# A change to a kernel

A Trainium2 kernel in raw Bass. Each change is traced through the code before it is run; then its result is given, and at the end why.

## The inputs

From the reference program:

~~~python
kernel_name = 'mk_cond_seq_d2_seqx_r4_787b85'
~~~

The reference program's inputs, by name, type and shape:

~~~text
x: float32 [2, 1024, 288]
cond_1152: float32 [2, 288]
L0_cond_W_qkv: float32 [288, 864]
L0_cond_b_qkv: float32 [864]
L0_cond_W_proj: float32 [288, 288]
L0_cond_b_proj: float32 [288]
L0_cond_W_fc1: float32 [288, 1152]
L0_cond_b_fc1: float32 [1152]
L0_cond_W_fc2: float32 [1152, 288]
L0_cond_b_fc2: float32 [288]
L0_cond_W_ada: float32 [288, 1728]
L0_cond_b_ada: float32 [1728]
L1_cond_w_adaln: float32 [288, 1728]
L1_cond_b_adaln: float32 [1728]
L1_cond_w_qkv: float32 [288, 864]
L1_cond_b_qkv: float32 [864]
L1_cond_w_proj: float32 [288, 288]
L1_cond_b_proj: float32 [288]
L1_cond_w_gate: float32 [288, 4]
L1_cond_w1: float32 [4, 288, 1152]
L1_cond_b1: float32 [4, 1152]
L1_cond_w2: float32 [4, 1152, 288]
L1_cond_b2: float32 [4, 288]
~~~

## The kernel

This version passes the check below. Parts that the changes do not touch are left out, as marked.

~~~python
from contextlib import ExitStack
import concourse.bass as bass
from concourse import mybir
ACT = mybir.ActivationFunctionType
ALU = mybir.AluOpType
AX_X = mybir.AxisListType.X
F32 = mybir.dt.float32
F32R = mybir.dt.float32r
BF16 = mybir.dt.bfloat16
ds = bass.ds
P = 128
B, SEQ, C, H = 2, 1024, 288, 16
D = C // H
FF = 4 * C
E = 4
TOKENS = B * SEQ
TILES = TOKENS // P
FULL = C // P
REST = C - FULL * P
KC = FULL + 1
NF = FF // P
BLK = 512
TPB = BLK // P
# ... lines 24 to 29 stand in the diff
GROUPS = B * GPB
KT = SEQ // P
PARTS = ((0, 0), (1, 0), (0, 1))
I32 = mybir.dt.int32
# ... lines 34 to 37 left out
TOP_K = 2
EBLOCKS = TOP_K * TOKENS // EBLK + E - 1
DEAD_BLOCKS = EBLOCKS - TOP_K * TOKENS // EBLK
# ... lines 41 to 45 left out
W_LO = slice(REST, 2 * REST)
H_LO = slice(2 * REST, STACK)
# ... lines 48 to 52 left out
Q_TERMS, K_TERMS = (0, 0, 1), (0, 1, 0)
ROWS = len(Q_TERMS) * D
LANES = P // 2
PAIRS = HG // 2
# ... lines 57 to 74 left out
def row(ap, n):
    return ap.rearrange("(o c) -> o c", o=1).broadcast_to([n, ap.shape[0]])
def scopes(nc, ctx, stage, extra=()):
    def sb(name, shape, dt):
        return ctx.enter_context(nc.sbuf_tensor(f"{stage}_{name}", shape, dt))
    def banks(name, n, width=1):
        shape = [P, 512] if width == 1 else [P, width, 512]
        return [ctx.enter_context(nc.psum_tensor(f"{stage}_{name}{i}", shape, F32)) for i in range(n)]
    sems = list(extra)
    @ctx.callback
    def _():
        nc.clear_and_free_semaphores(sems)
        nc.all_engine_barrier()
    def sem(name):
# ... lines 89 to 94 stand in the diff
AW = 6 * C // NA
MOD_PARTS = (0, 1, 3, 4)
def ada_rows(nc, ps, sc, w, j, n):
    r = CK + 1 if j == 0 else CK
    return nc.tensor.matmul(ps[32 * n:32 * n + B, 0:AW], sc[0:r, j, :], w[0:r, j, n * AW:(n + 1) * AW],
                            start=(j == 0), stop=(j == NK - 1), tile_position=(0, 32 * n))
def ada_columns(nc, T, psT, arow, n):
    for j, (c0, r) in enumerate(CHUNK):
        at = slice((j * 4 + n) * B, (j * 4 + n + 1) * B)
        a0 = MOD_PARTS[n] * C + c0
        if j < FULL:
            last = nc.tensor.transpose(psT[0:P, at], arow[:, a0:a0 + P], T.ident[0:B, 0:B])
            continue
        for m in range(len(PARTS)):
            last = nc.tensor.matmul(psT[m * REST:(m + 1) * REST, at], arow[:, a0:a0 + REST], T.ident[0:B, 0:B],
                                    start=True, stop=True, tile_position=(0, m * REST))
    return last
def ada_modulation(nc, T, l, psT):
    for j, (_, r) in enumerate(CHUNK):
        last = nc.vector.tensor_tensor(T.mod[l][0:r, :, j], psT[0:r, j * 4 * B:(j + 1) * 4 * B].rearrange(
            "p (n b) -> p n b", n=4), T.plus[0:r], ALU.add)
# ... lines 116 to 119 left out
class FirstNorm:
# ... lines 121 to 136 left out
    def variance(self, nc, dve):
# ... lines 138 to 142 left out
        nc.vector.tensor_scalar(self.veps[:], self.mv[:, :, 1], EPS, None, ALU.add).then_inc(self.var_ready, 1)
# ... lines 144 to 157 left out
def modulation(nc, T, x, cond, W):
    with ExitStack() as ctx:
        sb, banks, sem = scopes(nc, ctx, "ada")
# ... lines 161 to 164 left out
        arow = sb("ada_rows0", [B, 6 * C], F32)
# ... lines 166 to 182 left out
        rows_ready = sem("rows_ready")
        rows_out = sem("rows_out")
# ... lines 185 to 190 left out
        def _(sp):
# ... lines 192 to 198 left out
            sp.dma_start(T.X[:, TPB:TILES, 0:C], tiles[:, TPB:TILES, :]).then_inc(T.x_rest_in, 16)
            sp.wait_ge(w_qkv_in, 16 * CHUNK_LOADS)
        @block.gpsimd
        def _(pool):
            nc.gpsimd.memset(T.ident[:], 0.0).then_inc(ident0, 1)
# ... lines 204 to 218 left out
            nc.gpsimd.tensor_copy(T.sel_parts[:], both[:]).then_inc(sel_ready, 1)
            pool.wait_ge(sel_ready, 4)
        @block.scalar
        def _(act):
# ... lines 223 to 225 left out
            act.wait_ge(rows_ready, 1)
            for n in range(NA // 2, NA):
                nc.scalar.activation(arow[:, n * AW:(n + 1) * AW], ps[32 * n:32 * n + B, 0:AW], ACT.Copy
                                     ).then_inc(rows_out, 1)
            F.root(nc, act)
            F.apply(nc, act, T.X)
            for n, (part, b) in enumerate(gates):
                act.wait_ge(gate_ready, n + 1)
                nc.scalar.activation(T.gate[0][:, part // 3, b, :], psG[n][:, 0:C], ACT.Copy).then_inc(gate_out, 1)
        @block.vector
        def _(dve):
# ... lines 237 to 248 left out
            dve.wait_ge(rows_ready, 1)
            for n in range(NA // 2):
                nc.vector.tensor_copy(arow[:, n * AW:(n + 1) * AW], ps[32 * n:32 * n + B, 0:AW]).then_inc(rows_out, 1)
# ... lines 252 to 256 left out
        def _(pe):
# ... lines 258 to 263 left out
            last.then_inc(rows_ready, 1)
            pe.wait_ge(rows_out, NA)
# ... lines 266 to 272 left out
def wait_alone(eng, sem, value, passed):
    eng.wait_ge(sem, value)
    eng.sem_inc(passed, 1)
class Steps:
    def __init__(self, sem):
        self.sem, self.n = sem, 0
# ... lines 279 to 302 left out
def norm_variance(nc, dve, N, X, i):
    for t in range(TPB):
        last = nc.vector.bn_stats(N.stats[:, t, :], X[:, ds(i * TPB + t, 1), 0:C].rearrange("p o c -> p (o c)"))
# ... lines 306 to 308 left out
        last = nc.vector.bn_aggr(N.mv[:, t, :], N.stats[:, t, :])
    last.then_inc(N.steps, 1)
    dve.wait_ge(N.steps, i * 3 + 2)
    nc.vector.tensor_scalar(N.veps[:], N.mv[:, :, 1], EPS, None, ALU.add).then_inc(N.var_ready, 1)
# ... lines 313 to 323 left out
        last = nc.scalar.activation(N.xn[:, t, :], x, ACT.Identity, scale=N.rstd[:, t:t + 1], bias=N.shift[:, t:t + 1])
    last.then_inc(N.xn_ready, 1)
def norm_transposes(nc, pe, N, T, psT, i, xn=None):
# ... lines 327 to 342 left out
def norm_modulate(nc, act, N, mod, which, psT, b, hT, i):
    def high(j):
        act.wait_ge(N.h_ready, (i + 1) * KC + j + 1)
        nc.scalar.activation(hT(*part_places(j)[0]), N.h[0:CHUNK[j][1], j, :], ACT.Copy).then_inc(N.hi_ready, 1)
    for j, (_, r) in enumerate(CHUNK):
# ... lines 348 to 358 left out
        (hi, _), (lo, rows) = part_places(j)
# ... lines 360 to 364 left out
def split_high(nc, w, f32, whi):
    for j, (_, r) in enumerate(CHUNK):
        hi = HI + j if j < FULL else STK
        nc.scalar.activation(w[0:r, hi, :], f32[0:r, j, :], ACT.Copy).then_inc(whi, 1)
# ... lines 369 to 392 left out
        self.nc, self.T, self.pieces, self.raw, self.wparts = nc, T, pieces, raw, wparts
# ... lines 394 to 413 left out
        nc, T, raw, n = self.nc, self.T, self.raw, self.next
# ... lines 415 to 424 left out
        at, lo = (W_LO, 0) if strips else (slice(0, P), 1)
# ... lines 426 to 447 left out
def qkv_stage(nc, T, l, W, pieces, later=None):
    with ExitStack() as ctx:
        sb, banks, sem = scopes(nc, ctx, f"qkv{l}")
# ... lines 451 to 461 left out
        psV = banks("v", 2)
# ... lines 463 to 497 left out
        def _(pool):
# ... lines 499 to 505 left out
            nc.gpsimd.memset(T.KS0[:].bitcast(F32), 1.0).then_inc(v_filled, 1)
# ... lines 507 to 517 left out
        def _(act):
            act.sem_inc(N.h_ready, KC)
            for c in range(QK_CHUNKS):
                act.sem_inc(stored[c], 16 * stores[c])
            act.sem_inc(N.std_ready, 1)
# ... lines 523 to 540 left out
        def _(dve):
            dve.sem_inc(v_out, 2)
            dve.sem_inc(N.parts_ready, KC)
            dve.sem_inc(N.steps, 3)
            dve.sem_inc(N.var_ready, 1)
            dve.sem_inc(N.shift_ready, 1)
# ... lines 547 to 551 left out
            def body(i, more):
                if more:
                    norm_variance(nc, dve, N, T.X, i + 1)
                for c in range(QK_CHUNKS):
                    r = chunk_rows(c)
                    dve.wait_ge(high_ready, i * QK_CHUNKS + c + 1)
                    nc.vector.scalar_tensor_tensor(out=parts[c][0:r, 1, :], in0=psQ[c % QK_BANKS][0:r, :],
                                                   scalar=bqk[0:r, c:c + 1], in1=parts[c][0:r, 0, :].bitcast(F32),
                                                   op0=ALU.add, op1=ALU.subtract
# ... lines 561 to 564 left out
                for t in range(TPB):
# ... lines 566 to 568 left out
                    nc.vector.tensor_tensor(dst, psV[t % 2][:, 0:C].rearrange("p (g j d) -> p g j d", g=GPB, j=HG),
                                            bv[:].rearrange("p (g j d) -> p g j d", g=GPB, j=HG),
                                            ALU.add).then_inc(v_out, 1)
                    if more and t == 2:
                        norm_low(nc, dve, N, hT_of(i + 1), i + 1)
            over_blocks(dve, body)
        @block.tensor
# ... lines 576 to 582 stand in the diff
                for c in range(QK_CHUNKS):
                    r = chunk_rows(c)
                    c0 = c * CHUNK_HEADS * D
                    if c >= QK_BANKS:
                        pe.wait_ge(low_ready, i * QK_CHUNKS + c - QK_BANKS + 1)
                    for n, (ws, hs, rows) in enumerate(PASSES):
                        if c == 0 and n % len(PARTS) == 0:
                            pe.wait_ge(N.parts_ready, (i + 1) * KC + n // len(PARTS) + 1)
                        last = nc.tensor.matmul(psQ[c % QK_BANKS][0:r, :], w[0:rows, ws, c0:c0 + r], hT[0:rows, hs, at:at + BLK],
# ... lines 592 to 595 left out
                for t in range(TPB):
                    pe.wait_ge(v_out, i * TPB + t + 1)
                    for n, (ws, hs, rows) in enumerate(PASSES):
                        last = nc.tensor.matmul(psV[t % 2][:, 0:C], hT[0:rows, hs, at + t * P:at + (t + 1) * P],
# ... lines 600 to 605 left out
UNITS = HG * TPB
PER_STEP = UNITS // KT
AHEAD = 6
TURN_LEAD, COPY_LAG, RECIP_LAG, SPREAD_LAG = 3, 1, 4, 7
def unit_at(q):
    span, n = divmod(q, UNITS)
    i, p, t = 1 - n % 2, n // 2 // TPB, n // 2 % TPB
    return span // HALVES, span % HALVES, i, p, t
def units_of(st):
    first = UNITS + AHEAD + PER_STEP * st
# ... lines 616 to 620 left out
    span, rest = divmod(st + TURN_LEAD, KT)
    return span if rest == 0 and 0 < span < SPANS else None
def span_behind(st, lag):
    span, rest = divmod(st - lag, KT)
    return span - 1 if rest == 0 and span > 0 else None
def ring_counts():
    n, maxima, turned, divided = 0, {}, {}, {}
    for q in range(UNITS + AHEAD):
        n += 1
        if q == UNITS - 1:
            maxima[0] = n
        if q == UNITS + 1:
            n += 1
            turned[0] = n
    for st in range(STEPS):
        for q in units_of(st):
            n += 1
            if q % UNITS == UNITS - 1:
                maxima[q // UNITS] = n
# ... lines 640 to 647 left out
def attention_stage(nc, T, l, W, pieces):
    with ExitStack() as ctx:
        early = l == 0
        sb, banks, sem = scopes(nc, ctx, f"att{l}", T.stored + ([T.x_rest_in, T.ada_in] if early else []))
        QS = [T.QS0] + [sb(f"QS{s}", [P, HALVES, PAIRS, BLK], F32R) for s in range(1, SLOTS)]
        KS = [T.KS0] + [sb(f"KS{s}", [P, PAIRS, SEQ], F32R) for s in range(1, SLOTS)]
        PR = [sb(f"probs{s}", [P, HG, BLK], F32) for s in range(2)]
        negm = [sb(f"neg_max{half}", [P, UNITS], F32) for half in range(HALVES)]
        mrow = sb("neg_max_rows", [UNITS, 2, P], F32R)
        OZ = [sb(f"OZ{s}", [P, BLK], F32) for s in range(HALVES)]
        sums = [sb(f"sums{s}", [P, HG * BLK // P], F32) for s in range(HALVES)]
# ... lines 659 to 665 stand in the diff
        else:
            wgate = sb("w_gate_rows", [P, C, E], F32)
            G = sb("router_rows", [P, B, C, E], F32)
            prod = sb("router_products", [P, C, E], F32)
        psS = banks("scores", 3)
        psM = banks("for_max", 2, 2)
        psO = banks("out", 1)[0]
# ... lines 673 to 678 left out
        ring_ready = sem("ring_ready")
        ring_read = sem("ring_read")
# ... lines 681 to 687 left out
        last_inverse = sem("last_inverted")
# ... lines 689 to 692 left out
        rows_ready = sem("rows_ready")
        rows_out = sem("rows_out")
        cols_ready = sem("cols_ready")
        cols_out = sem("cols_out")
# ... lines 697 to 702 stand in the diff
        ROWS_AT, COLUMNS_AT, MOD_AT = (1, 3, 5), 8, 13
        maxima, turned, divided = ring_counts()
        def score_bank(st, n):
            if st < TAIL or n < 3:
                return psS[(HG * min(st, TAIL) + n) % 3][:]
            return psM[st % 2][:, 1, :]
        block = ctx.enter_context(nc.Block())
        @block.sync
        def _(sp):
            def store_max(span):
                g, half = divmod(span, HALVES)
                sp.wait_ge(ring_read, turned[span])
                for i in range(2):
                    for e in range(2):
                        at = i * LANES + ROWS + e
                        sp.dma_start(QS[g % SLOTS][at:at + 1, half, :, :].bitcast(F32),
                                     mrow[i * UNITS // 2:(i + 1) * UNITS // 2, e, :].bitcast(F32)
                                     ).then_inc(m_loaded[half], 16)
            def turn_sums(span):
                g, half = divmod(span, HALVES)
                rows = slice(D, P, 32)
# ... lines 724 to 728 left out
                for e in range(2):
                    sp.dma_start(RR[half][slice(D + e, P, 32), :].bitcast(F32), inv[half][:, e, :].bitcast(F32)
                                 ).then_inc(inv_in[half], 16)
            if early:
                sp.wait_ge(rows_out, NA)
                sp.dma_start(T.ada_scr, arow[:, 0:6 * C]).then_inc(row_stored, 16)
                sp.wait_ge(row_stored, 16)
                for dst, part in spread_rows:
                    src = T.ada_scr[:, part * C:(part + 1) * C].rearrange("(o b) c -> o b c", o=1)
                    sp.dma_start(dst, src.broadcast_to([P, B, C])).then_inc(wide_in, 16)
# ... lines 739 to 753 left out
        def _(pool):
# ... lines 755 to 819 left out
            for g in range(1, GROUPS):
# ... lines 821 to 825 left out
                if g == SLOTS - 1:
                    if early:
                        pool.wait_ge(wide_in, 16 * len(spread_rows))
                        nc.gpsimd.tensor_scalar(T.mrow[:, 1], T.mrow[:, 1], 1.0, None, ALU.add).then_inc(plus_added, 1)
                    pool.wait_ge(wp_in, 16 * (H + 1))
                    for b in reversed(range(B)):
                        nc.gpsimd.tensor_tensor(T.wp[:, b, :, 0:C], T.wp[:, 0, :, 0:C],
                                                T.gate[l][:, 0, b:b + 1, :].broadcast_to([P, GPB, C]), ALU.mult
# ... lines 834 to 837 left out
            if early:
# ... lines 839 to 841 left out
        @block.scalar
        def _(act):
            def finish(span):
                act.wait_ge(pv_done, (span + 1) * KT)
# ... lines 846 to 856 stand in the diff
                if st >= 2:
                    act.wait_ge(pv_done, st - 1)
                for n, j in enumerate(head_order(st)):
                    act.wait_ge(scores_ready, HG * st + n + 1)
                    nc.scalar.activation(PR[st % 2][:, j, :], score_bank(st, n), ACT.Exp, scale=SCALE
# ... lines 862 to 866 left out
        def _(dve):
            ring = 0
            def reduce(q):
                nonlocal ring
                g, half, i, p, t = unit_at(q)
                c = i * UNITS // 2 + p * TPB + t
                dve.wait_ge(ring_ready, ring + 1)
                nc.vector.tensor_reduce(negm[half][:, c:c + 1], psM[ring % 2][:].rearrange("p a n -> p (a n)"),
                                        AX_X, ALU.max, negate=True).then_inc(ring_read, 1)
# ... lines 876 to 882 stand in the diff
                nc.vector.tensor_copy(mrow[:, 0, :], turn).then_inc(mhi_ready, 1)
                dve.wait_ge(mhi_ready, span + 1)
                last = nc.vector.tensor_tensor(mrow[:, 1, :], turn, mrow[:, 0, :].bitcast(F32), ALU.subtract)
                last.then_inc(ring_read, 1)
                ring += 1
# ... lines 888 to 896 left out
            def divide(span):
                nonlocal ring
                g, half = divmod(span, HALVES)
                dve.wait_ge(ring_ready, ring + 1)
                nc.vector.tensor_tensor(T.O[:, g, half * BLK:(half + 1) * BLK], OZ[half][:], psM[ring % 2][:, 0, :],
                                        ALU.mult).then_inc(ring_read, 1)
                ring += 1
            def last_divide(span):
                g, half = divmod(span, HALVES)
                dve.wait_ge(ring_ready, ring + 1)
                nc.vector.reciprocal(last[:], psM[ring % 2][:, 0, :]).then_inc(last_inverse, 1)
# ... lines 908 to 915 stand in the diff
                    dve.wait_ge(cols_ready, 1)
                    ada_modulation(nc, T, 1, psC).then_inc(cols_out, 1)
            for st in range(STEPS):
                for q in units_of(st):
                    reduce(q)
# ... lines 921 to 928 left out
        def _(pe):
            ring = 0
            def ring_free():
                if ring >= 2:
                    pe.wait_ge(ring_read, ring - 1)
            def max_half(q, keys):
                nonlocal ring
                g, half, i, p, t = unit_at(q)
                s = g % SLOTS
                if keys == 0:
                    if q % (HALVES * UNITS) == 0 and g:
                        pe.wait_ge(loaded[s], ((g - (0 if s else SLOTS)) // SLOTS + 1) * LOADS)
                    ring_free()
                rows = slice(i * LANES, i * LANES + ROWS)
                last = nc.tensor.matmul(psM[ring % 2][:, keys, :], QS[s][rows, half, p, t * P:(t + 1) * P],
                                        KS[s][rows, p, keys * BLK:(keys + 1) * BLK], start=True, stop=True)
                if keys == 1:
                    last.then_inc(ring_ready, 1)
# ... lines 947 to 955 stand in the diff
                nonlocal ring
                g, half = divmod(span, HALVES)
                pe.wait_ge(inv_in[half], 32 * g + 32)
                ring_free()
                nc.tensor.matmul(psM[ring % 2][:, 0, :], T.sel_parts[:], RR[half][:], start=True, stop=True
                                 ).then_inc(ring_ready, 1)
                ring += 1
            def score(st, n):
# ... lines 964 to 973 left out
                elif st == TAIL:
                    pe.wait_ge(ring_read, maxima[SPANS - 1])
                elif st >= TAIL + 2:
                    pe.wait_ge(exp_done, HG * (st - 1))
                rows = slice(i * LANES, i * LANES + ROWS + 2)
# ... lines 979 to 981 left out
            def weigh(st, n0, n1):
# ... lines 983 to 988 left out
                for j in range(HG):
                    last = nc.tensor.matmul(psO[32 * j:32 * j + 32, n0:n1], T.V[:, g, k, 32 * j:32 * j + 32],
                                            PR[st % 2][:, j, n0:n1], start=(k == 0 and n0 == 0),
# ... lines 992 to 1000 stand in the diff
                if q in ROWS_AT:
                    for n in range(NA):
                        last = ada_rows(nc, psA, T.sc, T.w_ada, ROWS_AT.index(q), n)
                    if q == ROWS_AT[-1]:
                        last.then_inc(rows_ready, 1)
                if COLUMNS_AT <= q < COLUMNS_AT + 4:
                    if q == COLUMNS_AT:
                        pe.wait_ge(rows_out, NA)
                    last = ada_columns(nc, T, psC, arow, q - COLUMNS_AT)
# ... lines 1010 to 1022 stand in the diff
                cut = BLK // 2 if units and plain and st and (st - 1) % KT else 0
                score(st, 0)
                if units:
                    max_half(units[0], 0)
                score(st, 1)
                if units:
                    max_half(units[0], 1)
# ... lines 1030 to 1032 left out
                if units:
                    max_half(units[1], 0)
                score(st, 3)
                if units:
                    max_half(units[1], 1)
                if st:
                    weigh(st - 1, cut, BLK)
                if (span := span_turned(st)) is not None:
                    turn(span)
                if (span := span_behind(st, SPREAD_LAG)) is not None:
                    spread(span)
            weigh(STEPS - 1, 0, BLK)
            pe.wait_ge(oz_ready, SPANS)
# ... lines 1046 to 1057 stand in the diff
        raw = [sb(f"w_f32{n}", [P, FF], F32) for n in range(2)]
        raw_in = [sem(f"raw_in{n}") for n in range(2)]
        hi_split = sem("hi_split")
        piece_split = sem("piece_split")
# ... lines 1062 to 1109 left out
        def _(act):
            act.sem_inc(N.h_ready, KC)
# ... lines 1112 to 1122 left out
        def _(dve):
            dve.sem_inc(N.parts_ready, KC)
            def update(i):
                for t in range(TPB):
                    dve.wait_ge(proj_ready, i * TPB + t + 1)
                    x = T.X[:, ds(i * TPB + t, 1), 0:C].rearrange("p o c -> p (o c)")
                    nc.vector.tensor_tensor(x, psP[t][:, 0:C], x, ALU.add).then_inc(added, 1)
# ... lines 1130 to 1133 left out
            def body(i, before, more):
                if more:
                    update(i + 1)
                norm_low(nc, dve, N, lambda slot, rows: T.hT[rows, slot, ds(i * BLK, BLK)], i)
            over_inner_blocks(dve, body)
        @block.tensor
        def _(pe):
            pe.sem_inc(N.xt_ready, KC)
            def project(i):
                b, half = divmod(i, HALVES)
                for t in range(TPB):
                    if i:
                        pe.wait_ge(added, (i - 1) * TPB + t + 1)
                    at = half * BLK + t * P
                    for g in range(GPB):
                        last = nc.tensor.matmul(psP[t][:, 0:C], T.O[:, b * GPB + g, at:at + P], T.wp[:, b, g, 0:C],
                                                start=(g == 0), stop=(g == GPB - 1))
                    last.then_inc(proj_ready, 1)
            project(0)
# ... lines 1153 to 1159 stand in the diff
        RING = 3
        LAG = 2
        w1, w2, b1, b2 = T.w1, T.w2, T.b1, T.b2
        taken = 0
        def in_O(name, shape, dt):
            nonlocal taken
# ... lines 1166 to 1169 left out
        g32 = [in_O(f"gelu{n}", [P, BLK], F32) for n in range(RING)]
        upd = in_O("update", [P, TPB, C], F32)
        gb2 = in_O("gated_b2", [P, B, C], F32)
        hp = [sb(f"hidden_parts{n}", [P, 2, BLK], F32R) for n in range(RING)]
# ... lines 1174 to 1176 left out
        psH = banks("hidden", RING)
        psY = banks("y", YB)
# ... lines 1179 to 1193 left out
        def _(sp):
            load_w_qkv(sp, T, following, next_in)
            sp.wait_ge(blank_ready, 1)
            for t in range(ETILES):
                sp.dma_start(T.slots.rearrange("(k t p) r -> t p k r", t=ETILES, p=P)[t],
                             blank[:, t:t + 1, :].broadcast_to([P, SLOT_ROWS // EBLK, ROW])).then_inc(blank_out, 16)
# ... lines 1200 to 1216 left out
        def _(act):
            for k in range(NBLK * NF):
                act.wait_ge(h_ready, k + 1)
                if k >= RING:
                    act.wait_ge(parts_ready, k - RING + 1)
# ... lines 1222 to 1226 left out
        def _(dve):
# ... lines 1228 to 1237 left out
            def add(i):
# ... lines 1239 to 1241 left out
                nc.vector.tensor_tensor(x, x, upd[:], ALU.add).then_inc(updated, 1)
            for k in range(NBLK * NF):
                i, f = divmod(k, NF)
                dve.wait_ge(gelu_ready, k + 1)
                if k >= RING:
                    dve.wait_ge(used, k - RING + 1)
                nc.vector.tensor_copy(hp[k % RING][:, 0, :], g32[k % RING][:]).then_inc(hi_ready, 1)
# ... lines 1249 to 1260 left out
                if f == NF // 2:
                    if i == 0:
                        dve.wait_ge(biased, 1)
                    for t in range(TPB):
                        x = T.X[:, i * TPB + t, 0:C]
                        last = nc.vector.tensor_tensor(x, x, gb2[:, i // HALVES, :], ALU.add)
# ... lines 1267 to 1269 left out
            add(NBLK - 1)
        @block.tensor
        def _(pe):
            def up(k):
                i, f = divmod(k, NF)
                if k >= RING:
                    pe.wait_ge(gelu_ready, k - RING + 1)
                for n, (ws, hs, rows) in enumerate(PASSES):
                    last = nc.tensor.matmul(psH[k % RING][:], w1[0:rows, ws, f * P:(f + 1) * P],
                                            T.hT[0:rows, hs, i * BLK:(i + 1) * BLK],
                                            start=(n == 0), stop=(n == len(PASSES) - 1))
                last.then_inc(h_ready, 1)
            def down(k):
                i, f = divmod(k, NF)
                pe.wait_ge(parts_ready, k + 1)
                for t in range(TPB):
# ... lines 1286 to 1288 left out
                    for n, (wpart, hpart) in enumerate(PARTS):
                        last = nc.tensor.matmul(psY[m % YB][:, 0:C], hp[k % RING][:, hpart, t * P:(t + 1) * P],
                                                w2[:, wpart, f, :], start=(f == 0 and n == 0),
                                                stop=(f == NF - 1 and n == 2))
                last.then_inc(used, 1)
            for k in range(NBLK * NF):
                up(k)
                if k >= LAG:
# ... lines 1297 to 1302 stand in the diff
    w1 = [own(scope, f"w1_parts{n}_", [P, SLOT, FF], F32R) for n in range(2)]
    w1_at = nc.sbuf_base - SLOT * FF * 4
    with ExitStack() as ctx:
        sb, banks, sem = scopes(nc, ctx, f"experts{l}")
        NG = len(ROUTED)
        RING, LAG, XG = 3, 2, 4
        GT = max(n for _, n in ROUTED)
        def placed(at, end):
            def take(name, shape, dt):
                nonlocal at
# ... lines 1313 to 1328 left out
        HR = rt("slot_rows", [P, TILES, ROW], F32)
# ... lines 1330 to 1339 left out
        first = rt("first_slots", [P, E], F32)
# ... lines 1341 to 1369 left out
        hp = [ot(f"hidden_parts{n}", [P, 2, EBLK], F32R) for n in range(RING)]
# ... lines 1371 to 1373 left out
        g32 = [wt(f"gelu{n}", [P, EBLK], F32) for n in range(RING)]
        yb = wt("y_biased", [P, ETILES, C], F32)
        gfull = wt("gate_rows", [P, ETILES, C], F32)
        psP = banks("proj", TPB)
        psT = banks("turned", 2)
        psL = banks("logits", 1)[0]
        psC = banks("counts", 1)[0]
        psH, psY = psP[0:RING], [psP[RING], psL, psC]
# ... lines 1382 to 1391 left out
        centered = sem("centered")
        scaled = sem("scaled")
        ex_ready = sem("ex_ready")
        pos_ready = sem("pos_ready")
# ... lines 1396 to 1401 stand in the diff
        xhi_ready = sem("xhi_ready")
        xparts_ready = sem("xparts_ready")
        up_ready = sem("up_ready")
        gelu_ready = sem("gelu_ready")
# ... lines 1406 to 1417 left out
        def _(dve):
            def add(j):
                dve.wait_ge(proj_ready, j + 1)
                x = T.X[:, j, :]
                nc.vector.tensor_tensor(x, psP[j % TPB][:, 0:CE], x, ALU.add).then_inc(added, 1)
            def statistics(i):
                j0, n = ROUTED[i]
                dve.wait_ge(added, j0 + n)
                if i:
                    dve.wait_ge(norm_steps, 3 * i)
                    dve.wait_ge(scaled, j0)
                    dve.wait_ge(route_steps, route.n)
                for t in range(n):
                    last = nc.vector.bn_stats(stats[:, t, :], T.X[:, j0 + t, 0:C])
# ... lines 1432 to 1437 left out
                nc.vector.tensor_scalar(veps[:, 0:n], mv[:, 0:n, 1], EPS, None, ALU.add).then_inc(var_ready, 1)
# ... lines 1439 to 1442 left out
            def rows(i):
                j0, n = ROUTED[i]
                b = j0 * P // SEQ
                dve.wait_ge(norm_steps, 3 * i + 3)
                for t in range(n):
# ... lines 1448 to 1454 left out
                    nc.vector.scalar_tensor_tensor(out=h, in0=h, scalar=rstd[:, t:t + 1], in1=T.mrow[:, 0, b, :],
                                                   op0=ALU.mult, op1=ALU.add).then_inc(scaled, 1)
            def over_experts(ap, n):
                return ap.rearrange("p (t o) -> p t o", o=1).broadcast_to([P, n, E])
            def choose(i):
                n = ROUTED[i][1]
                j0, b = ROUTED[i][0], ROUTED[i][0] * P // SEQ
# ... lines 1462 to 1502 left out
            def weights(i):
                j0, n = ROUTED[i]
# ... lines 1505 to 1514 left out
            def place(i):
                j0, n = ROUTED[i]
# ... lines 1517 to 1561 left out
                seen["rows"] = route(nc.vector.scalar_tensor_tensor(out=row_of[:], in0=eb[:], scalar=float(SLOTS_PER_E),
                                                                    in1=off[:], op0=ALU.mult, op1=ALU.add))
# ... lines 1564 to 1586 left out
            def split(b, f):
                k = b * NF + f
                dve.wait_ge(gelu_ready, k + 1)
                if k >= RING:
                    dve.wait_ge(used, k - RING + 1)
                nc.vector.tensor_copy(hp[k % RING][:, 0, :], g32[k % RING][:]).then_inc(hi_ready, 1)
# ... lines 1593 to 1636 left out
        def _(sp):
# ... lines 1638 to 1647 left out
            for i, (j0, n) in enumerate(ROUTED):
                sp.wait_ge(added, j0 + n)
# ... lines 1650 to 1659 left out
            sp.wait_ge(row_out, 16 * TOP_K * TILES)
# ... lines 1661 to 1674 left out
            sp.dma_start(out.rearrange("b (q r) c -> (b q) (r c)", r=TILES),
                         T.acc[0:TOKENS].rearrange("(q r) c -> q (r c)", r=TILES)).then_inc(stored, 16)
            sp.wait_ge(stored, 16)
        @block.gpsimd
        def _(pool):
# ... lines 1680 to 1695 left out
            consts(nc.gpsimd.tensor_scalar(first[:], nums[:, 0:E], float(SLOTS_PER_E), None, ALU.mult))
# ... lines 1697 to 1699 left out
            nc.gpsimd.iota(HR[:, :, ID_AT].bitcast(I32), [[P, TILES]], base=0, channel_multiplier=1).then_inc(filled, 1)
            for b in range(B):
                half = slice(b * TILES // B, (b + 1) * TILES // B)
                nc.gpsimd.memset(HR[:, half, FLAG_AT], float(b)).then_inc(filled, 1)
            pool.wait_ge(filled, 1 + B)
            for i, (j0, n) in enumerate(ROUTED):
                pool.wait_ge(route_steps, seen["weights", i])
                for t in range(n):
                    pool.wait_ge(scaled, j0 + t + 1)
                    for r in range(TOP_K):
# ... lines 1710 to 1715 stand in the diff
                for t in range(ETILES):
                    n = b * ETILES + t
                    pool.wait_ge(y_ready, n + 1)
                    if b:
                        pool.wait_ge(added_out, 16 * ETILES * b)
                    nc.gpsimd.indirect_dma_start(
                        T.acc[:, :], bass.IndirectOffsetOnAxis(xg[b % XG][:, t, ID_AT:ID_AT + 1].bitcast(U32), 0),
                        y[b % 2][:, t, :], None, compute_op=ALU.add).then_inc(added_out, 16)
# ... lines 1724 to 1726 left out
        def _(act):
# ... lines 1728 to 1736 left out
            def high(b):
                for j in range(KC):
# ... lines 1739 to 1744 left out
                    nc.scalar.activation(xT[b % 2][rows, hi, :], src, ACT.Copy).then_inc(xhi_ready, 1)
# ... lines 1746 to 1749 left out
            for b in range(EBLOCKS):
                if b:
                    e = act.value_load(e_of[0:1, b:b + 1], min_val=0, max_val=E - 1)
                for f in range(NF):
                    k = b * NF + f
                    act.wait_ge(up_ready, k + 1)
                    if k >= RING:
                        act.wait_ge(parts_ready, k - RING + 1)
# ... lines 1758 to 1762 left out
        def _(pe):
# ... lines 1764 to 1795 left out
            def turn_rows(b):
                pe.wait_ge(xg_in[b % XG], 16 * (b // XG + 1))
                if b:
                    pe.wait_ge(xparts_ready, KC * b)
                x = xg[b % XG]
                for k in range(FULL):
                    for t in range(ETILES):
                        last = nc.tensor.transpose(psT[0][:, k * EBLK + t * P:k * EBLK + (t + 1) * P],
                                                   x[:, t, k * P:(k + 1) * P], T.ident[:])
                last.then_inc(xg_turned, 1)
                for t in range(ETILES):
                    for n in range(len(PARTS)):
                        last = nc.tensor.matmul(psT[1][n * REST:(n + 1) * REST, t * P:(t + 1) * P],
                                                x[:, t, FULL * P:C], T.ident[:], start=True, stop=True,
                                                tile_position=(0, n * REST))
                last.then_inc(xg_turned, 1)
            def up(b, f):
# ... lines 1813 to 1816 left out
                if k >= RING:
                    pe.wait_ge(gelu_ready, k - RING + 1)
                for n, (ws, hs, rows) in enumerate(PASSES):
                    last = nc.tensor.matmul(psH[k % RING][:, 0:EBLK], w1[b % 2][0:rows, ws, f * P:(f + 1) * P],
# ... lines 1821 to 1823 left out
            def down(k):
# ... lines 1825 to 1831 left out
                for t in range(ETILES):
                    n = b * ETILES + t
                    if f == 0 and n >= RING:
                        pe.wait_ge(yb_ready, n - RING + 1)
                    for i, (wpart, hpart) in enumerate(PARTS):
                        last = nc.tensor.matmul(psY[n % RING][:, 0:C], hp[k % RING][:, hpart, t * P:(t + 1) * P],
# ... lines 1838 to 1847 stand in the diff
                    k = b * NF + f
                    if k >= LAG:
                        down(k - LAG)
                    if b + 1 < EBLOCKS and f == 5:
                        turn_rows(b + 1)
# ... lines 1853 to 1867 left out
def program(nc, A, out):
# ... lines 1869 to 1871 left out
    with ExitStack() as ctx:
        sb = lambda name, shape, dt: ctx.enter_context(nc.sbuf_tensor(name, shape, dt))
        T = Shared()
        T.X = sb("X", [P, TILES, CE], F32)
        T.route = sb("router_constants", [P, 2, B, E], F32)
        T.ident = sb("ident", [P, P], F32)
        T.mod = [sb(f"mod{l}", [P, 4, KC, B], F32) for l in range(2)]
        T.gate = [sb(f"gate{l}", [P, 2, B, C], F32) for l in range(2)]
        T.mrow = sb("mlp_norm_rows1", [P, 2, B, C], F32)
        T.sel = sb("sel", [P, P], F32)
        T.sel_parts = sb("sel_parts", [P, P], F32R)
        T.sc = sb("silu_cond", [CK + 1, NK, B], F32)
        T.pick = sb("pick_entry", [B, B, P], F32)
        T.plus = sb("plus_one", [P, 4, B], F32)
        T.x_rest_in = nc.alloc_semaphore(name="x_rest_in")
        T.ada_in = nc.alloc_semaphore(name="w_ada1_in")
        T.qk_scr = nc.dram_tensor("qk_halves", (GROUPS, 2, 2, HG * D, SEQ), F32).ap()
        T.slots = nc.dram_tensor("slot_rows", (SLOT_ROWS, ROW), F32).ap()
        T.ada_scr = nc.dram_tensor("ada_rows", (B, 6 * C), F32).ap()
        T.acc = nc.dram_tensor("sums_of_experts", (TOKENS + EBLK, C), F32).ap()
        T.w1_scr = nc.dram_tensor("w1_parts", (E, P, SLOT, FF), F32).ap()
        T.w2_scr = nc.dram_tensor("w2_parts", (E, P, 2, NF, C), F32).ap()
        T.O = sb("heads_out", [P, GROUPS, SEQ], F32)
        T.O_at = nc.sbuf_base - GROUPS * SEQ * 4
        T.w_qkv = T.O[:].rearrange("p g n -> p (g n)")[:, GROUPS * SEQ - KC * 3 * C:].rearrange("p (k n) -> p k n", k=KC)
        flat = T.O[:].rearrange("p g n -> p (g n)")
        T.w_ada = flat[0:CK + 1, GROUPS * SEQ - NK * 6 * C:].rearrange("p (k n) -> p k n", k=NK)
        T.xn0 = [flat[:, at:at + TPB * C].rearrange("p (t c) -> p t c", t=TPB) for at in (0, 3 * BLK + 6 * C)]
        T.wp = sb("w_proj", [P, B, GPB, CE], F32)
        T.wp_at = nc.sbuf_base - B * GPB * CE * 4
        splits = [(layers[1], e, e, kind, k) for e in range(E) for kind in (1, 2) for k in range(KC)]
        modulation(nc, T, A["x"], A["cond_1152"], layers[0])
        for l, W in enumerate(layers):
            own = lambda scope, name, shape, dt: scope.enter_context(nc.sbuf_tensor(f"{name}{l}", shape, dt))
            with ExitStack() as scope:
                T.stored = [nc.alloc_semaphore(name=f"stored{l}_{c}") for c in range(QK_CHUNKS)]
# ... lines 1908 to 1942 left out
~~~

## The check

Each version is built for the chip and then run in the instruction-level simulator with its race detector on. The run must end, and the outputs must be finite and agree with the reference within bounds. A version can fail by a data race, a semaphore race, a deadlock, NaN or inf, wrong values, a read of memory that it has not written, or a refusal by the build. The simulator fills memory that was never written with NaN and refuses most reads of bytes that still belong to an earlier tile.

## Change 1, to the kernel above

~~~diff
--- before.py
+++ after.py
@@ -24,6 +24,7 @@
 NBLK = TOKENS // BLK
 HALVES = SEQ // BLK
 EPS = 1e-6
+LARGEST = 3.0e38
 SCALE = float(D) ** -0.5
 HG = 4
 GPB = H // HG
@@ -89,6 +90,10 @@
         sems.append(nc.alloc_semaphore(name=f"{stage}_{name}"))
         return sems[-1]
     return sb, banks, sem
+def keep_busy(nc, T, bank, n):
+    many = T.sel_parts[:].rearrange("p (o n) -> p o n", o=1).broadcast_to([P, 4, P])
+    for _ in range(n):
+        nc.tensor.matmul(bank.rearrange("p (o n) -> p o n", o=4), T.sel_parts[:], many, start=True, stop=True)
 CK = C // 3
 NK = C // CK
 NA = P // 32
@@ -576,7 +581,9 @@
         def _(pe):
             pe.sem_inc(N.xt_ready, KC)
             pe.sem_inc(N.xn_ready, 1)
+            keep_busy(nc, T, psV[0][:], 4)
             norm_transposes(nc, pe, N, T, psT, 0, T.xn0[l])
+            keep_busy(nc, T, psV[0][:], 3)
             pe.wait_ge(w_ready, KC)
             for i in range(NBLK):
                 at = i % 2 * BLK
@@ -659,7 +666,7 @@
         full = sb("inverse", [P, HG * BLK // P], F32)
         inv = [sb(f"inverse_parts{s}", [P, 2, HG * BLK // P], F32R) for s in range(HALVES)]
         RR = [sb(f"inverse_rows{s}", [P, BLK], F32R) for s in range(HALVES)]
-        last = sb("last_inverse", [P, BLK], F32)
+        last = PR[0][:, 0, :]
         if pieces:
             S = Splitter(nc, T, pieces, sb("w_f32", [P, FF], F32), [sb(f"w_parts{n}", [P, 2, FF], F32R) for n in range(2)],
                          sem)
@@ -697,6 +704,19 @@
         row_stored = sem("row_stored")
         wide_in = sem("wide_in")
         plus_added = sem("plus_added")
+        diff_ready = sem("diff_ready")
+        gain_ready = sem("gain_ready")
+        minus_ready = sem("minus_ready")
+        minus = sb("minus_keys", [P, PAIRS, BLK], F32R)
+        gains = [PR[1][:, n, :] for n in range(2)]
+        PLAIN, HEAD_SLOTS = 2, 3
+        HEAD_ITEMS = UNITS + AHEAD + 1
+        def head_item(q):
+            return q + (q > UNITS + 1)
+        def head_banks(n):
+            if n % HEAD_SLOTS < 2:
+                return psM[n % HEAD_SLOTS][:, 0, :], psM[n % HEAD_SLOTS][:, 1, :]
+            return psS[2][:], psO[:]
         arow = PR[0][0:B].rearrange("p j n -> p (j n)")
         psA, psC = psS[0], psS[1]
         spread_rows = [(T.gate[1][:, 0], 2), (T.gate[1][:, 1], 5), (T.mrow[:, 0], 3), (T.mrow[:, 1], 4)]
@@ -846,11 +866,20 @@
                 if span >= HALVES:
                     act.wait_ge(ring_read, divided[span - HALVES])
                 nc.scalar.activation(OZ[span % HALVES][:], psO[:], ACT.Copy).then_inc(oz_ready, 1)
+            nc.scalar.activation(minus[:], T.KS0[:, :, 0:BLK].bitcast(F32), ACT.Copy, scale=-1.0).then_inc(minus_ready, 1)
+            for q in range(PLAIN, UNITS + AHEAD):
+                n = head_item(q)
+                act.wait_ge(diff_ready, q - PLAIN + 1)
+                if q >= PLAIN + 2:
+                    act.wait_ge(ring_read, head_item(q - 2) + 1)
+                nc.scalar.activation(gains[q % 2], head_banks(n)[1], ACT.Relu).then_inc(gain_ready, 1)
+                if early and q == ROWS_AT[-1]:
+                    act.wait_ge(rows_ready, 1)
+                    for a in range(NA):
+                        nc.scalar.activation(arow[:, a * AW:(a + 1) * AW], psA[32 * a:32 * a + B, 0:AW], ACT.Copy
+                                             ).then_inc(rows_out, 1)
+            act.wait_ge(ring_read, HEAD_ITEMS)
             if early:
-                act.wait_ge(rows_ready, 1)
-                for n in range(NA):
-                    nc.scalar.activation(arow[:, n * AW:(n + 1) * AW], psA[32 * n:32 * n + B, 0:AW], ACT.Copy
-                                         ).then_inc(rows_out, 1)
                 act.wait_ge(row_stored, 16)
                 act.wait_ge(cols_ready, 1)
             for st in range(STEPS):
@@ -876,7 +905,7 @@
                 ring += 1
             def max_rows(span):
                 nonlocal ring
-                turn = psM[ring % 2][0:UNITS, 0, 0:P]
+                turn = (psM[ring % 2][:, 0, :] if span else head_banks(ring)[0])[0:UNITS, 0:P]
                 dve.wait_ge(ring_ready, ring + 1)
                 if span:
                     dve.wait_ge(m_loaded[(span - 1) % HALVES], 64 * ((span - 1) // HALVES + 1))
@@ -908,8 +937,22 @@
                 dve.wait_ge(last_inverse, 1)
                 nc.vector.tensor_tensor(T.O[:, g, half * BLK:(half + 1) * BLK], OZ[half][:], last[:], ALU.mult
                                         ).then_inc(ring_read, 1)
+            def head_max(q):
+                nonlocal ring
+                g, half, i, p, t = unit_at(q)
+                c = i * UNITS // 2 + p * TPB + t
+                here = head_banks(ring)[0]
+                dve.wait_ge(ring_ready, ring + 1)
+                dve.wait_ge(gain_ready, q - PLAIN + 1)
+                nc.vector.tensor_tensor_reduce(out=here, in0=here, in1=gains[q % 2], scale=-1.0, scalar=LARGEST,
+                                               op0=ALU.add, op1=ALU.min, accum_out=negm[half][:, c:c + 1]
+                                               ).then_inc(ring_read, 1)
+                ring += 1
             for q in range(UNITS + AHEAD):
-                reduce(q)
+                if q < PLAIN:
+                    reduce(q)
+                else:
+                    head_max(q)
                 if q == UNITS + 1:
                     max_rows(0)
                 if early and q == MOD_AT:
@@ -947,9 +990,13 @@
                     ring += 1
             def turn(span):
                 nonlocal ring
-                ring_free()
+                if span:
+                    ring_free()
+                else:
+                    head_free()
                 pe.wait_ge(ring_read, maxima[span])
-                nc.tensor.transpose(psM[ring % 2][0:UNITS, 0, 0:P], negm[span % HALVES][:], T.ident[:]
+                at = (psM[ring % 2][:, 0, :] if span else head_banks(ring)[0])[0:UNITS, 0:P]
+                nc.tensor.transpose(at, negm[span % HALVES][:], T.ident[:]
                                     ).then_inc(ring_ready, 1)
                 ring += 1
             def spread(span):
@@ -992,9 +1039,26 @@
                                             stop=(k == KT - 1 and n1 == BLK), tile_position=(0, 32 * j))
                 if n1 == BLK:
                     last.then_inc(pv_done, 1)
-            def unit(q):
-                max_half(q, 0)
-                max_half(q, 1)
+            def head_free():
+                if ring >= HEAD_SLOTS:
+                    pe.wait_ge(ring_read, ring - HEAD_SLOTS + 1)
+            def head_unit(q):
+                nonlocal ring
+                g, half, i, p, t = unit_at(q)
+                rows = slice(i * LANES, i * LANES + ROWS)
+                queries = T.QS0[rows, half, p, t * P:(t + 1) * P]
+                first, second = (T.KS0[rows, p, keys * BLK:(keys + 1) * BLK] for keys in range(2))
+                head_free()
+                if q == PLAIN:
+                    pe.wait_ge(minus_ready, 1)
+                here, other = head_banks(ring)
+                if q >= PLAIN:
+                    nc.tensor.matmul(other, queries, second, start=True, stop=False)
+                    nc.tensor.matmul(other, queries, minus[rows, p, :], start=False, stop=True).then_inc(diff_ready, 1)
+                else:
+                    nc.tensor.matmul(other, queries, second, start=True, stop=True)
+                nc.tensor.matmul(here, queries, first, start=True, stop=True).then_inc(ring_ready, 1)
+                ring += 1
             def ada(q):
                 if q == ROWS_AT[0]:
                     pe.wait_ge(T.ada_in, 32)
@@ -1010,13 +1074,14 @@
                     if q == COLUMNS_AT + 3:
                         last.then_inc(cols_ready, 1)
             for q in range(UNITS + AHEAD):
-                unit(q)
+                head_unit(q)
                 if early:
                     ada(q)
                 if q == UNITS + 1:
                     turn(0)
             if early:
                 pe.wait_ge(cols_out, 1)
+            pe.wait_ge(ring_read, HEAD_ITEMS)
             for st in range(STEPS):
                 units = list(units_of(st))
                 plain = span_turned(st) is None and span_behind(st, SPREAD_LAG) is None
@@ -1046,12 +1111,14 @@
             ring_free()
             nc.tensor.matmul(psM[ring % 2][:, 0, :], T.sel[:], OZ[HALVES - 1][:], start=True, stop=True
                              ).then_inc(ring_ready, 1)
+            keep_busy(nc, T, psO[:], 12)
 def project_stage(nc, T, l, W):
     with ExitStack() as ctx:
         sb, banks, sem = scopes(nc, ctx, f"proj{l}")
         N = Norm(sb, sem)
         psT = banks("xT", KC)
         psP = banks("proj", TPB)
+        psF = banks("idle", 1)[0]
         proj_ready = sem("proj_ready")
         added = sem("added")
         weights_in = sem("weights_in")
@@ -1153,7 +1220,10 @@
             for i in range(NBLK):
                 if i + 1 < NBLK:
                     project(i + 1)
+                else:
+                    keep_busy(nc, T, psF[:], 24)
                 norm_transposes(nc, pe, N, T, psT, i)
+            keep_busy(nc, T, psF[:], 6)
 def mlp_stage(nc, T, l, W, pieces, following):
     with ExitStack() as ctx:
         sb, banks, sem = scopes(nc, ctx, f"mlp{l}")
@@ -1297,6 +1367,7 @@
                     down(k - LAG)
             for k in range(NBLK * NF - LAG, NBLK * NF):
                 down(k)
+            keep_busy(nc, T, psH[0][:], 10)
 ROUTED = [(0, 3), (3, 5), (8, 5), (13, 3)]
 def experts_stage(nc, T, own, scope, l, W, out):
     w2all = own(scope, "w2_parts", [P, E, 2, NF, C], F32R)
@@ -1396,6 +1467,7 @@
         route_steps = sem("route_steps")
         filled = sem("rows_filled")
         row_out = sem("row_out")
+        nearly_out = sem("nearly_out")
         w2_in = sem("w2_in")
         xg_in = [sem(f"xg_in{n}") for n in range(XG)]
         xg_turned = sem("xg_turned")
@@ -1710,6 +1782,8 @@
                         nc.gpsimd.indirect_dma_start(
                             T.slots[:, :], bass.IndirectOffsetOnAxis(slots[:, j0 + t, r:r + 1], 0),
                             HR[:, j0 + t, :], None).then_inc(row_out, 16)
+                    if j0 + t == TILES - 2:
+                        pool.sem_inc(nearly_out, 1)
             def add_out(b):
                 if b == 0:
                     pool.wait_ge(acc_in, 16 * NG)
@@ -1838,10 +1912,12 @@
                                                 w2all[:, ds(experts[b], 1), wpart, f, :].rearrange("p o c -> p (o c)"),
                                                 start=(f == 0 and i == 0), stop=(f == NF - 1 and i == len(PARTS) - 1))
                 last.then_inc(used, 1)
-            turn_rows(0)
             pe.wait_ge(added, TILES)
             pe.wait_ge(route_steps, seen["counts_read"])
             pe.wait_ge(route_steps, seen["experts"])
+            pe.wait_ge(nearly_out, 1)
+            keep_busy(nc, T, psP[RING][:], 16)
+            turn_rows(0)
             for b in range(EBLOCKS):
                 for f in range(NF):
                     up(b, f)
~~~

### Trace

1. Hunks in order.
 - `LARGEST` constant and helper `keep_busy`: stationary `T.sel_parts`, moving a zero-step [P,4,P] view of it, output one whole bank.
 - qkv PE: 4 + 3 `keep_busy` matmuls into `psV[0]`.
 - attention: `last` becomes `PR[0][:, 0, :]`. Semaphores `diff_ready`, `gain_ready`, `minus_ready`. Tile `minus` [P,2,512] F32R. `gains` in PR[1]. Three head slots: psM[0], psM[1], (psS[2], psO).
 - ACT: writes `minus`, then 20 Relu copies; the arow copies move inside that loop.
 - DVE: `max_rows` bank choice, and `head_max`.
 - PE: `turn` bank and wait, `head_free`, `head_unit`, a wait for `HEAD_ITEMS`, 12 fillers into psO.
 - project: new bank psF, 24 + 6 fillers. mlp: 10 fillers into psH[0].
 - experts: semaphore `nearly_out`, one pool increment, `turn_rows(0)` moved below waits, 16 fillers into `psP[RING]`.

2. `keep_busy` operands. K is 128, the moving count 4*128 = 512, and the output 512 fp32 is one bank. Both inputs are F32R from SBUF. `T.sel_parts` is written by `nc.gpsimd.tensor_copy(T.sel_parts[:], both[:])` in modulation, before the stage-end `all_engine_barrier`. The tile is allocated in `program` and outlives every stage.

3. qkv: can a filler collide with a reader of psV[0]? DVE reads it only after a V matmul, and that matmul follows the fillers on PE. Matmuls start and complete in program order, as the Trainium skill's TensorE page says. The V group restarts its own accumulation, so the filler sums vanish.

4. Semaphore arithmetic of the head. UNITS = 4*4 = 16, AHEAD = 6, so q = 0..21. The turn after q = 17 is item 18, and q = 18 becomes item 19; `head_item(q)` = q + (q > 17) agrees. There are 23 items, and HEAD_ITEMS = 23. `ring_counts` gives maxima[0] = 16 and turned[0] = 19, matching item 18 being read.

5. First trips. q = 0: PE writes psM[0] halves 1 and 0, ring_ready = 1, and `reduce` reads `psM[ring % 2]` = psM[0]. q = 1 uses psM[1] on both sides. q = 2: slot 2, `other` = psO, `here` = psS[2]; diff_ready = 1 after two matmuls into psO, first start=True, then start=False. ACT waits diff_ready 1, writes gains[0], gain_ready = 1. DVE waits ring_ready 3 and gain_ready 1. q = 3: `head_free` waits ring_read 1, so psM[0] has been read.

6. Is ACT's read of `other` finished before PE reuses the slot? PE waits `ring - HEAD_SLOTS + 1`, which means DVE finished the item; DVE had waited for its gain, which ACT increments on completing that read. While ACT reads `other`, PE writes `here`, a different bank, and DVE writes only `here`. No bank is shared by two engines.

7. gains reuse. q = 4 waits ring_read head_item(2)+1 = 3: q = 2 consumed. q = 20 waits head_item(18)+1 = 20, i.e. item 19 read, which is q = 18. The last, q = 21, waits 21, item 20. PR[1] next receives Exp at st = 1, after ACT's wait for 23.

8. Turn item 18: 18 % 3 = 0, psM[0][:,0,:]. PE waits 16 in both waits; item 15 (slot 0) is read by then. DVE's `ring` is 18 at `max_rows(0)`, so `head_banks(18)[0]` is the same bank. All 16 columns of negm[0] are written: two by `reduce`, fourteen by `head_max`.

9. Do concurrent row tiles share a bank? `i` alternates between partitions 0..53 and 64..117, and the Trainium skill's PSUM page warns of writes from different row tiles to one bank. Within an item all matmuls use the same rows; the next user of the slot waits for the DVE. Closed by `pe.wait_ge(ring_read, ring - HEAD_SLOTS + 1)`.

10. Value: `other` = S2 - S1, gain = relu(S2 - S1), `here` = S1. (S1 + gain) * -1 reduced by min from 3e38 is -max, as wanted, reading `scale` as applied before the reduction. The Trainium skill does not describe this instruction's scale. Its tensors are one PSUM input and one SBUF input with fp32 PSUM output, which the PSUM rules allow. Rounding in this stabiliser is the same for every key of a query, since one mrow is used.

11. `minus` reads all 128 partitions of KS0. Pad rows come from `memset(T.KS0[:]..., 1.0)` in qkv, and data rows are already present because the old first units read them without a wait. Negation is exact on F32R values. PE waits minus_ready at q = 2.

12. Early path, possible cycle. PE at q = 8 waits rows_out 4. ACT reaches the arow copies after gain q = 5, needing diff_ready 4 and ring_read 4; PE supplies the first, DVE the second from gains 2 and 3. PE's q = 8 slot wait is ring_read 6, item 5, whose gain precedes the copies. DVE waits cols_ready after q = 13, while PE gives it at q = 11 needing only ring_read 9. No cycle. psA = psS[0] and psC = psS[1] are outside the head slots, and arow is in PR[0], not PR[1].

13. Leaving the head: PE waits 23 before score(0,0), so psS[2] and psO are drained. PE and DVE both hold ring = 23 and use psM[1] next. No wait was dropped: row_stored and cols_ready remain on ACT.

14. `last` in PR[0]: the final reciprocal follows ring_ready of the last sel matmul, which follows `pe.wait_ge(oz_ready, SPANS)`, itself after the last pv_done. All Exp writes and weigh reads are over. The psO fillers come after the same wait, so ACT's final read is done.

15. project: KC = 3, TPB = 4, plus psF is 8 banks, exactly full. mlp: psH[0] last holds k = 33; `down(35)` waited parts_ready 36, which DVE gives after gelu_ready 36, so ACT has read it.

16. experts: psP[3] is a projection bank until DVE's `added` reaches TILES, which PE waits for. Its next use is psY[0], by PE with a start. `nearly_out` is raised once, at j0+t = 14 (ROUTED (13,3), t = 1).

17. Could the moved `turn_rows(0)` deadlock? It would if DVE waited, itself or through another engine, for xg_turned before the step seen["experts"]. The DVE order is in lines left out. Its gather needs all scatters, hence the placing on DVE, and PE's removed position gave nothing to routing that is printed.

18. Space: `minus` adds 4096 bytes and the old `last` frees 2048, net +2048 per partition. The total cannot be formed from the printed lines.

19. Weighing: no printed line shows a fault. The riskiest new access is ACT's read of `other` in psO/psM against PE's reuse, closed by `dve.wait_ge(gain_ready, q - PLAIN + 1)` before the ring_read increment. What remains is the hidden DVE order in experts, the space total and the scale meaning. The forecast is that it passes.

Verdict before the run: it passes the check (chance of passing: 80 in 100).

### Result

The version passed the check. It also gave the right result on a Trainium2 chip.

## Why change 1 passed

A near version failed with a semaphore race:

~~~text
SemaphoreRace: PE (I-20667) waits for semaphore $117 experts1_row_out >= 464, which can be met by Pool (I-18478) (incremented it to 16), Pool (I-18481) (incremented it to 32), Pool (I-18485) (incremented it to 48), Pool (I-18488) (incremented it to 64), Pool (I-18492) (incremented it to 80), Pool (I-18495) (incremented it to 96), Pool (I-18500) (incremented it to 112), Pool (I-18503) (incremented it to 128), Pool (I-18507) (incremented it to 144), Pool (I-18510) (incremented it to 160), Pool (I-18514) (incremented it to 176), Pool (I-18517) (incremented it to 192), Pool (I-18521) (incremented it to 208), Pool (I-18524) (incremented it to 224), Pool (I-18528) (incremented it to 240), Pool (I- [cut]
~~~

From that version to this one:

~~~diff
--- before.py
+++ after.py
@@ -1468,4 +1468,5 @@
         filled = sem("rows_filled")
         row_out = sem("row_out")
+        nearly_out = sem("nearly_out")
         w2_in = sem("w2_in")
         xg_in = [sem(f"xg_in{n}") for n in range(XG)]
@@ -1782,4 +1783,6 @@
                             T.slots[:, :], bass.IndirectOffsetOnAxis(slots[:, j0 + t, r:r + 1], 0),
                             HR[:, j0 + t, :], None).then_inc(row_out, 16)
+                    if j0 + t == TILES - 2:
+                        pool.sem_inc(nearly_out, 1)
             def add_out(b):
                 if b == 0:
@@ -1913,5 +1916,5 @@
             pe.wait_ge(route_steps, seen["counts_read"])
             pe.wait_ge(route_steps, seen["experts"])
-            pe.wait_ge(row_out, 16 * (TOP_K * TILES - 3))
+            pe.wait_ge(nearly_out, 1)
             keep_busy(nc, T, psP[RING][:], 16)
             turn_rows(0)
~~~

The most fragile place is the PE's new hold before its fillers and `turn_rows(0)`. The near version used `pe.wait_ge(row_out, 16 * (TOP_K * TILES - 3))`, which is 16 * (32 - 3) = 464. The total is 512, from 32 scatters that each add 16. The DMA page of the Trainium skill says the 16 engines finish independently and that DMAs sharing one semaphore can fill a partial count between them. A count of 464 therefore identifies no particular DMAs. The message reports exactly this for `experts1_row_out >= 464`, and its list of Pool increments is cut.

In this version `pe.wait_ge(nearly_out, 1)` waits on a semaphore with a single increment. `if j0 + t == TILES - 2:` is true once, at j0 = 13, t = 1, so one `pool.sem_inc(nearly_out, 1)` can meet it. Pool reaches that line after issuing 30 scatters. The line paces the PE and is no proof that rows have landed.

None is needed there. The fillers read `T.sel_parts`, `turn_rows` has its own `pe.wait_ge(xg_in[b % XG], 16 * (b // XG + 1))`, and the printed wait on `row_out` is for the full total: `sp.wait_ge(row_out, 16 * TOP_K * TILES)`.

In the attention head, `dve.wait_ge(gain_ready, q - PLAIN + 1)` before the `ring_read` increment keeps bank reuse ordered.

The trace in hindsight. The forecast was right. Step 16 decided the place that the near version broke: `nearly_out` is raised once, at tile 14. It did not say why a single increment matters, or that it marks issue and not completion, and step 19 named another access as riskiest. Steps 4 to 8 and 12 close the head's real risks with correct counts: 23 items, maxima 16, turned 19.

Step 17 rested on the left-out DVE order, step 18 on an unformed total and step 10 on a guess about `scale`. The pass settles all three for the check: no deadlock, enough space, and values within bounds. The reported right result on the chip supports the values there as well. How the near version behaves on a chip: not run.

To carry over. When a change delays one engine until most of a series of DMAs is under way, check that the wait is not for a partial count on the semaphore those DMAs share, unless each increment that it does not count is ordered after the wait or after the increments that it counts. A separate semaphore with one increment on the issuing queue is unambiguous, but with no wait for the DMAs and no drain before it on that queue it shows issue only, so any reader of the data still needs a wait or a drain that proves the completion of the DMAs that wrote it.
